# A change to a kernel

A Trainium2 kernel in raw Bass. Each change is traced through the code before it is run; then its result is given, and at the end why.

## The inputs

From the reference program:

~~~python
kernel_name = 'mk_prb_d1_jaxref_r8_3d9be5'
~~~

The reference program's inputs, by name, type and shape:

~~~text
L0_attn_x: float32 [16, 256, 128]
L0_attn_Wq: float32 [8, 8]
L0_attn_Wk: float32 [8, 8]
L0_attn_Wv: float32 [8, 8]
L0_ffn_gate_w: float32 [128, 16]
L0_ffn_gate_b: float32 [16]
L0_ffn_w1: float32 [16, 128, 176]
L0_ffn_b1: float32 [16, 176]
L0_ffn_w3: float32 [16, 128, 176]
L0_ffn_b3: float32 [16, 176]
L0_ffn_w2: float32 [16, 176, 128]
L0_ffn_b2: float32 [16, 128]
L0_ffn_sw1: float32 [128, 352]
L0_ffn_sb1: float32 [352]
L0_ffn_sw3: float32 [128, 352]
L0_ffn_sb3: float32 [352]
L0_ffn_sw2: float32 [352, 128]
L0_ffn_sb2: float32 [128]
~~~

## The kernel

This version passes the check below. Parts that the changes do not touch are left out, as marked.

~~~python
import concourse.bass as bass
from concourse import mybir
from contextlib import ExitStack
ALU = mybir.AluOpType
ACT = mybir.ActivationFunctionType
AX = mybir.AxisListType
F32 = mybir.dt.float32
BF16 = mybir.dt.bfloat16
I32 = mybir.dt.int32
U32 = mybir.dt.uint32
P = 128
C, T = 16, 256
N = C * T
NT = N // P
# ... lines 15 to 20 stand in the diff
F2 = 2 * F
SF = 352
SCH = [(0, 128), (128, 128), (256, 96)]
NB = len(SCH)
CT = C // (NG // 2)
NS = 80
# ... lines 27 to 32 stand in the diff
K_ID, K_BLK, K_U, K_ONE = 0, 128, 256, 384
K_BO = 512
K_REV = K_BO + H
K_TILE = K_REV + NE
K_TOK = K_TILE + NS
K_TOK2 = K_TOK + NT
K_PAD = K_TOK2 + NT
K_EPS = K_PAD + NS
KW = K_EPS + 2
NY = 2 * N + NS * P
class Chain:
    def __init__(self, eng, sem):
        self.eng, self.sem, self.base, self.n = eng, sem, 0, 0
    def did(self, ins):
        ins.then_inc(self.sem, 1)
        self.n += 1
    def sync(self, ins=None):
        if ins is not None:
            self.did(ins)
        self.eng.wait_ge(self.sem, self.base + self.n)
    def turn(self, start, it, per):
        self.base, self.n = start + it * per, 0
    def after(self, total):
        self.base, self.n = 0, total
def build(nc, d):
    ctx = ExitStack()
    with ctx:
        def sb(name, shape, dt=F32):
            return ctx.enter_context(nc.sbuf_tensor(name, shape, dt))
        def sem(name):
            return ctx.enter_context(nc.semaphore(name))
        xslot = nc.dram_tensor("xslot", (NS * P, ROW), F32).ap()
# ... lines 65 to 79 stand in the diff
        wbd = sb("wbd", [P, 3, P])
        mbd = sb("mbd", [P, P])
        gw = sb("gw", [P, NE])
        gb = sb("gb", [P, NE])
        sw1 = sb("sw1", [P, SF])
        sw3 = sb("sw3", [P, SF])
        sw2 = sb("sw2", [P, NB, P])
        sbc = sb("sbc", [P, NB, 2])
        fw = sb("fw", [P, NS * ROW])
        fill = fw[:, :].rearrange("p (s r) -> p s r", r=ROW)
        w13 = fw[:, 0:NE * F2]
        w2 = fw[0:FH, NE * F2:NE * (F2 + 2 * P)]
        braw = sb("braw", [P, NBIAS // P])
        bres = sb("bres", [P, NBIAS // P])
        bprt = sb("bprt", [P, 3, NBIAS // P], BF16)
        bsp = sb("bsp", [3, NBIAS], BF16)
        Vb = sb("Vb", [P, C, P])
        lg = sb("lg", [P, NT, NE])
        ex = sb("ex", [P, NT, NE])
        sd = sb("sd", [P, C, 2 * H])
        pr = sb("pr", [P, C, 2 * H])
        at = sb("at", [P, CT, 2, P])
        alt = sb("alt", [P, NT, 2])
        eq = sb("eq", [P, NT, NE])
# ... lines 104 to 113 stand in the diff
        ntl = sb("ntl", [P, NE], I32)
        idx = sb("idx", [P, 2, NT], I32)
        emf = sb("emf", [1, NS])
# ... lines 117 to 123 stand in the diff
        RX = sb("RX", [P, UN, ROW])
        meta = sb("meta", [P, UN, 2])
        prod_w = prod[:].rearrange("p b w -> p (b w)")
        rxT = prod_w[:, 0:2 * P].rearrange("p (b w) -> p b w", b=2)
        sg = prod_w[:, 2 * P:2 * P + 2 * F].rearrange("p (b w) -> p b w", b=2)
        ra = prod_w[:, 2 * P + 2 * F:2 * P + 4 * F].rearrange("p (b w) -> p b w", b=2)
        Qv_w = Qv[:].rearrange("p c e -> p (c e)")
        yb = Qv_w[:, 0:UN * P].rearrange("p (u e) -> p u e", e=P)
        raT = Qv_w[0:FH, UN * P:(UN + 4) * P].rearrange("p (b w) -> p b w", b=2)
        PS = ctx.enter_context(nc.psum_tensor("PS", [P, 8, 512], F32))
# ... lines 134 to 151 stand in the diff
        d_rx = [sem(f"d_rx{u}") for u in range(UN)]
        d_y = [sem(f"d_y{u}") for u in range(UN)]
        r_meta, r_tp, r_xt, r_up, r_sg, r_a, r_at, r_att, r_dn, r_y = (
            sem(n) for n in ("r_meta", "r_tp", "r_xt", "r_up", "r_sg", "r_a", "r_at", "r_att", "r_dn", "r_y"))
        d_yl = [sem(f"d_yl{b}") for b in range(YL)]
        d_o = [sem(f"d_o{b}") for b in range(YL)]
        p_gate = sem("p_gate")
        s_f1, s_f2 = sem("s_f1"), sem("s_f2")
        x_v = d["x"].rearrange("(t p) e -> p t e", p=P)
        out_v = d["out"].rearrange("(t p) e -> p t e", p=P)
        y_v = ydram[0:2 * N, :].rearrange("(p t k) e -> p t k e", t=NT, k=2)
        xs_v = xslot.rearrange("(s p) r -> s p r", p=P)
        def j_turn(j, u, ahead):
            return loop_it[0] + (u + ahead) // UN
        loop_it = [None]
        def steps(eng, run, top=None):
            turns = (NS - 4) // UN
            for j in range(-1, 3 + UN):
                run(j, j, True)
            with eng.Fori(1, turns) as it:
                loop_it[0] = it
                if top:
                    top(it)
                for u in range(3, 3 + UN):
                    run(it * UN + u, u, False)
            for j in range(3 + turns * UN, NS + 4):
                run(j, j, True)
        def has(j, fixed):
            return not fixed or 0 <= j < NS
# ... lines 181 to 188 stand in the diff
            sp.dma_start(w2, d["w2"]).then_inc(l_w2, 16)
            for k in range(2):
                for h in range(2):
                    sp.wait_ge(d_sc[k][h], 16 * (NT // 2))
            def load(j, u, turn):
                if turn is not None:
                    sp.wait_ge(r_tp, j - UN + 1)
                    sp.wait_ge(r_meta, j - UN + 1)
                sp.dma_start(RX[:, u, :], xs_v[j]).then_inc(d_rx[u], 16)
            for u in range(UN):
                load(u, u, None)
            with sp.Fori(0, NS // UN - 1) as it:
                for u in range(UN):
                    load((it + 1) * UN + u, u, it)
            for u in range(UN):
                sp.wait_ge(d_y[u], 16 * (NS // UN))
            def fetch(g, b):
                sp.dma_start(yl[:, b], y_v[:, bass.ds(g * GT, GT), :, :]).then_inc(d_yl[b], 16)
            for b in range(YL):
                fetch(b, b)
            with sp.Fori(0, NG // YL - 1) as it:
                for b in range(YL):
                    sp.wait_ge(s_f2, it * YL + b + 1)
                    fetch(it * YL + YL + b, b)
            for b in range(YL):
                sp.wait_ge(d_o[b], 16 * (NG // YL))
        @block.gpsimd
        def _(pool):
# ... lines 217 to 223 stand in the diff
            ch.did(pool.tensor_copy(fill[:, :, P:P + 1].bitcast(I32),
                                    kc[:, K_PAD:K_PAD + NS].bitcast(I32).rearrange("p (s a) -> p s a", a=1)))
            ch.did(pool.tensor_copy(XR[:, :, P:P + 1].bitcast(I32),
                                    kc[:, K_TOK:K_TOK + NT].bitcast(I32).rearrange("p (s a) -> p s a", a=1)))
            ch.sync()
            pool.dma_start(xslot.rearrange("(p s) r -> p (s r)", p=P),
# ... lines 230 to 249 stand in the diff
                        pool.wait_ge(d_sc[0][h], 16 * (NT // 2))
                        ch.sync(pool.tensor_copy(XR[:, half, P:ROW], alt[:, half, :]))
                    for t in range(half.start, half.stop):
                        pool.indirect_dma_start(xslot, bass.IndirectOffsetOnAxis(ap=idx[:, k, t:t + 1], axis=0),
                                                XR[:, t, :], None).then_inc(d_sc[k][h], 16)
            def run(j, u, fixed):
                if has(j + 1, fixed):
                    v = (u + 1) % UN
                    turn = (j + 1) // UN if fixed else None
                    pool.wait_ge(d_rx[v], 16 * (turn + 1) if fixed else j_turn(j, u, 1) * 16 + 16)
                    pool.wait_ge(d_y[v], 16 * turn if fixed else j_turn(j, u, 1) * 16)
                    gate()
                    pool.tensor_copy(meta[:, v, :], RX[:, v, P:ROW]).then_inc(r_meta, 1)
                if has(j - 3, fixed):
                    v = (u - 3) % UN
                    pool.wait_ge(r_y, j - 2)
                    pool.wait_ge(r_meta, j - 2)
                    gate()
                    pool.indirect_dma_start(ydram, bass.IndirectOffsetOnAxis(ap=meta[:, v, 0:1].bitcast(I32), axis=0),
                                            yb[:, v, :], None).then_inc(d_y[v], 16)
            steps(pool, run)
# ... lines 271 to 367 stand in the diff
                    dve.tensor_tensor(sS[0:m, b, c, :], sS[0:m, b, c, :], sG[0:m, b, c, :], ALU.mult).then_inc(s_sm, 1)
            def add_z(g, b):
                dve.wait_ge(s_z, g + 1)
                v = X[:, bass.ds(g * GT, GT), :].rearrange("p t e -> p (t e)")
                dve.tensor_tensor(v, PS[:, 4 + b, :], v, ALU.add).then_inc(s_za, 1)
            def attend(part):
                for k in range(CT):
                    c = part * CT + k
                    prv = pr[:, bass.ds(c, 1), :].rearrange("p a (b h) -> p (a b) h", b=2).rearrange(
                        "p b (h a) -> p b h a", a=1).to_broadcast([P, 2, H, D])
                    vbv = Vb[:, bass.ds(c, 1), :].rearrange("p a (h e) -> p a h e", h=H).to_broadcast([P, 2, H, D])
                    ins = dve.tensor_tensor(at[:, k].rearrange("p b (h e) -> p b h e", h=H), prv, vbv, ALU.mult)
                ins.then_inc(s_at, 1)
# ... lines 381 to 388 stand in the diff
            dve.tensor_tensor(sd[:], psS, mxa.rearrange("p (a r) -> p a r", a=1).to_broadcast([P, C, 2 * H]),
                              ALU.subtract).then_inc(s_ds, 1)
            dve.wait_ge(s_exa, 1)
            asum = se[:, 6:8, :].rearrange("p a e -> p (a e)")
            ch.sync(dve.tensor_reduce(asum, pr[:].rearrange("p c r -> p r c"), AX.X, ALU.add))
            ch.sync(dve.reciprocal(asum, asum))
            ch.sync(dve.tensor_tensor(pr[:], pr[:], asum.rearrange("p (a r) -> p a r", a=1).to_broadcast([P, C, 2 * H]), ALU.mult))
            dve.wait_ge(s_vb, C // GT)
            attend(0)
            dve.wait_ge(s_ax, 1)
            add_z(0, 0)
            add_z(1, 1)
            with dve.Fori(1, NG // 2) as it:
                for b in range(2):
                    gated(it * 2 + b, b)
                attend(it)
                dve.wait_ge(s_ax, it + 1)
                for b in range(2):
                    add_z(it * 2 + b, b)
            def run(j, u, fixed):
                if has(j - 0, fixed):
# ... lines 410 to 412 left out
                    dve.tensor_tensor(ra[:, b, :], sg[:, b, :], PS[:, 2 + b, F:F2], ALU.mult).then_inc(r_a, 1)
                if has(j - 2, fixed):
# ... lines 415 to 421 left out
                    dve.tensor_scalar(yb[:, v, :], PS[:, 6 + b, 0:P], meta[:, v, 1:2], None, ALU.mult).then_inc(r_y, 1)
            steps(dve, run)
            def close(g, b, it, first):
# ... lines 425 to 427 left out
                o = ob[:, b].rearrange("p (t e) -> p t e", t=GT)
                dve.tensor_tensor(o, yl[:, b, :, 0, :], X[:, bass.ds(g * GT, GT), :], ALU.add).then_inc(s_f1, 1)
                dve.wait_ge(s_f1, g + 1)
                dve.tensor_tensor(o, o, yl[:, b, :, 1, :], ALU.add).then_inc(s_f2, 1)
            for b in range(YL):
                close(b, b, 0, True)
            with dve.Fori(1, NG // YL) as it:
                for b in range(YL):
                    close(it * YL + b, b, it, False)
        @block.scalar
        def _(act):
            act.dma_start(braw[:], d["biases"]).then_inc(l_b, 16)
            act.dma_start(kc[:], d["kc"]).then_inc(l_kc, 16)
            act.dma_start(wqk[:].rearrange("p a b -> p (a b)"), d["wqk"]).then_inc(l_ws, 16)
            act.dma_start(gw[:], d["gate_w"]).then_inc(l_ws, 16)
            act.dma_start(gb[:], d["gate_b"].to_broadcast([P, NE])).then_inc(l_ws, 16)
            act.dma_start(sw1[:], d["sw1"]).then_inc(l_sh, 16)
            act.dma_start(sw3[:], d["sw3"]).then_inc(l_sh, 16)
            act.dma_start(sw2[:, 0:2, :], d["sw2"][0:256, :].rearrange("(c p) n -> p c n", p=P)).then_inc(l_sh, 16)
# ... lines 447 to 487 stand in the diff
                               ACT.Copy).then_inc(s_vb, 1)
            act.wait_ge(s_ds, 1)
            act.activation(pr[:].rearrange("p c r -> p (c r)"), sd[:].rearrange("p c r -> p (c r)"), ACT.Exp,
                           scale=float(P) ** -0.5).then_inc(s_exa, 1)
            with act.Fori(1, NG // 2) as it:
                for b in range(2):
                    act.wait_ge(s_z, it * 2 + b - 1)
                    for c in range(NB):
                        gates(it * 2 + b, b, c)
            def run(j, u, fixed):
                if has(j + 1, fixed):
                    b = (u + 1) % 2
                    act.wait_ge(r_tp, j + 2)
                    act.wait_ge(r_up, max(j, 0) if fixed else j)
                    act.activation(rxT[:, b, :], PS[:, b, 0:P], ACT.Copy).then_inc(r_xt, 1)
                if has(j, fixed):
                    b = u % 2
                    act.wait_ge(r_up, j + 1)
                    act.wait_ge(r_a, max(j - 1, 0) if fixed else j - 1)
                    act.activation(sg[:, b, :], PS[:, 2 + b, 0:F], ACT.Silu).then_inc(r_sg, 1)
                if has(j - 1, fixed):
                    b = (u - 1) % 2
                    act.wait_ge(r_at, j)
                    act.wait_ge(r_dn, max(j - 2, 0) if fixed else j - 2)
                    act.activation(raT[:, b, :], PS[0:FH, 4 + b, 0:2 * P], ACT.Copy).then_inc(r_att, 1)
            steps(act, run)
            with act.Fori(0, NG // YL) as it:
                for b in range(YL):
                    g = it * YL + b
                    act.wait_ge(s_f2, g + 1)
# ... lines 518 to 529 stand in the diff
                    ins = pe.transpose(PS[:, g % 2, t * P:(t + 1) * P], XR[:, g * GT + t, 0:P], ident)
                ins.then_inc(s_tp, 1)
# ... lines 532 to 542 stand in the diff
                    ins = pe.matmul(PS[:, 5, (g * GT + t) * H:(g * GT + t + 1) * H], prod[:, g % 2, t * P:(t + 1) * P],
                                    kc[:, K_BO:K_BO + H], start=True, stop=True)
# ... lines 545 to 551 stand in the diff
            def up(g, b, c, first):
                f, m = SCH[c]
                k = (c + b) % 2
                if not first:
                    pe.wait_ge(s_sg, 2 * (g * NB + c) - 2)
                xv = xnT[:, bass.ds(g * GW, GW)]
                pe.matmul(PS[0:m, k, :], sw1[:, f:f + m], xv, start=True, stop=True)
                pe.matmul(PS[0:m, 2 + k, :], sw3[:, f:f + m], xv, start=True, stop=True).then_inc(s_up, 1)
            def down(g, b, first):
                pe.wait_ge(s_sm, g * NB + NB)
                if not first:
                    pe.wait_ge(s_za, g - 1)
                for t in range(GT):
                    zt = PS[:, 4 + b, t * P:(t + 1) * P]
                    pe.matmul(zt, obf[0:3, :], bsp[:, NBIAS - P:NBIAS], start=True, stop=False)
                    for c, (_, m) in enumerate(SCH):
                        ins = pe.matmul(zt, sS[0:m, b, c, t * P:(t + 1) * P], sw2[0:m, c, :], start=False, stop=(c == NB - 1))
# ... lines 569 to 595 stand in the diff
            down(1, 1, True)
            with pe.Fori(1, NG // 2) as it:
                for b in range(2):
                    for c in range(NB):
                        up(it * 2 + b, b, c, False)
                for b in range(2):
                    down(it * 2 + b, b, False)
            pe.wait_ge(l_w13, 16)
            pe.wait_ge(l_w2, 16)
            pe.wait_ge(s_em, 1)
            pe.wait_ge(s_sg, 2 * NG * NB)
            pe.wait_ge(s_za, NG)
            held = [pe.alloc_register(f"expert{v}") for v in range(UN)]
            def read_expert(j, u):
                at = slice(j, j + 1) if isinstance(j, int) else bass.ds(j, 1)
                pe.reg_load(held[u % UN], emi[0:1, at])
            def expert(u):
                return pe.snap(held[u % UN], min_val=0, max_val=NE - 1)
            def run(j, u, fixed):
                if has(j + 1, fixed):
# ... lines 616 to 618 left out
                    pe.transpose(PS[:, b, 0:P], RX[:, v, 0:P], ident).then_inc(r_tp, 1)
                if has(j, fixed):
# ... lines 621 to 624 left out
                    pe.matmul(PS[:, 2 + b, 0:F2], obf[0:3, :], bsp[:, bass.ds(e * F2, F2)], start=True, stop=False)
                    pe.matmul(PS[:, 2 + b, 0:F2], rxT[:, b, :], w13[:, bass.ds(e * F2, F2)], start=False,
# ... lines 627 to 629 left out
                if has(j - 1, fixed):
# ... lines 631 to 633 left out
                    pe.transpose(PS[0:FH, 4 + b, 0:P], ra[:, b, 0:FH], ident)
                    pe.transpose(PS[0:FH, 4 + b, P:2 * P], ra[:, b, FH:F], ident).then_inc(r_at, 1)
                if has(j - 2, fixed):
                    b = u % 2
                    e = expert(u - 2)
                    pe.wait_ge(r_att, j - 1)
                    pe.wait_ge(r_y, max(j - 3, 0) if fixed else j - 3)
                    pe.matmul(PS[:, 6 + b, 0:P], obf[0:3, :], bsp[:, bass.ds(e * P + NE * F2, P)], start=True, stop=False)
                    for k in range(2):
                        ins = pe.matmul(PS[:, 6 + b, 0:P], raT[:, b, k * P:(k + 1) * P],
                                        w2[:, bass.ds(e * 2 * P + k * P, P)], start=False, stop=(k == 1))
                    ins.then_inc(r_dn, 1)
            read_expert(0, 0)
            steps(pe, run)
def constants():
    import numpy as np
    k = np.zeros((P, KW), np.float32)
# ... lines 651 to 657 stand in the diff
    k[:, K_TILE:K_TILE + NS] = np.arange(NS)
    kb = k.view(np.int32)
    kb[:, K_TOK:K_TOK + NT] = (i * NT + np.arange(NT)[None, :]) * 2
    kb[:, K_TOK2:K_TOK2 + NT] = kb[:, K_TOK:K_TOK + NT] + 1
    kb[:, K_PAD:K_PAD + NS] = 2 * N + i * NS + np.arange(NS)[None, :]
    k[:, K_EPS] = EPS
    return k
def arrays_of(inp):
    import numpy as np
    a = {n: np.asarray(v) for n, v in inp.items()}
    f = "L0_ffn_"
    w13 = np.concatenate([a[f + "w1"], a[f + "w3"]], axis=2)
    b13 = np.concatenate([a[f + "b1"], a[f + "b3"]], axis=1)
    r = {
        "x": a["L0_attn_x"].reshape(N, P),
        "kc": constants(),
        "wqk": np.concatenate([np.tile(a["L0_attn_Wq"], (H, H)), np.tile(a["L0_attn_Wk"], (H, H)),
                               np.tile(a["L0_attn_Wv"].T, (H, H))], axis=1),
        "gate_w": a[f + "gate_w"], "gate_b": a[f + "gate_b"].reshape(1, NE),
# ... lines 677 to 680 left out
        "w13": w13.transpose(1, 0, 2).reshape(P, NE * F2),
        "w2": a[f + "w2"].reshape(NE, 2, FH, P).transpose(2, 0, 1, 3).reshape(FH, NE * 2 * P),
# ... lines 683 to 689 left out
def kernel(**inputs):
# ... lines 691 to 696 left out
    return r.results[0]["out_0"].reshape(C, T, P)
~~~

## The check

Each version is built for the chip and then run in the instruction-level simulator with its race detector on. The run must end, and the outputs must be finite and agree with the reference within bounds. A version can fail by a data race, a semaphore race, a deadlock, NaN or inf, wrong values, a read of memory that it has not written, or a refusal by the build. The simulator fills memory that was never written with NaN and refuses most reads of bytes that still belong to an earlier tile.

## Change 1, to the kernel above

~~~diff
--- before.py
+++ after.py
@@ -15,6 +15,10 @@
 GT = 4
 NG = NT // GT
 GW = GT * P
+NQ = NG // 2
+QT = 2 * GT
+NPOOL = 1
+HT = NT // 2
 H, D = 16, 8
 NE, F = 16, 176
 FH = F // 2
@@ -27,6 +31,7 @@
 UN = 8
 ROW = P + 2
 YL = 4
+G_BANK = (4, 7)
 EPS = 1e-5
 BIG = 3.0e38
 NBIAS = NE * (F2 + P) + P
@@ -65,15 +70,14 @@
         ydram = nc.dram_tensor("ydram", (NY, P), F32).ap()
         bdram = nc.dram_tensor("bdram", (3, NBIAS), BF16).ap()
         kc = sb("kc", [P, KW])
-        ubf = sb("ubf", [P, P], BF16)
+        lbf = sb("lbf", [P, P], BF16)
         obf = sb("obf", [P, P], BF16)
         X = sb("X", [P, NT, P])
         XR = sb("XR", [P, NT, ROW])
         xnT = sb("xnT", [P, N])
         prod = sb("prod", [P, 2, GW])
-        yS = sb("yS", [P, 2, GW])
         st = sb("st", [P, NT, 6])
-        mv = sb("mv", [P, 3, NT])
+        mv = sb("mv", [P, NT, 2])
         rstd = sb("rstd", [P, NT])
         xsum = sb("xsum", [P, C])
         wqk = sb("wqk", [P, 3, P])
@@ -104,10 +108,9 @@
         lg2 = sb("lg2", [P, NT, NE])
         m1 = sb("m1", [P, NT, NE])
         m2 = sb("m2", [P, NT, NE])
-        mbf = sb("mbf", [P, NT, NE], BF16)
-        tj = sb("tj", [P, NE, NT])
-        gj = sb("gj", [P, NE, NT])
-        one = sb("one", [P, NE * NT])
+        mbf = sb("mbf", [P, NE, NT], BF16)
+        cum = sb("cum", [P, NE, NT], BF16)
+        keep = sb("keep", [P, NE, NT])
         slot = sb("slot", [P, NT, NE])
         sm = sb("sm", [P, 8, NT])
         se = sb("se", [P, 8, NE])
@@ -117,7 +120,7 @@
         emi = sb("emi", [1, NS], I32)
         sS = sb("sS", [P, 2, NB, GW])
         sG = sb("sG", [P, 2, NB, GW])
-        ecmp = Vb[0:1].rearrange("p c e -> p (c e)")[:, 0:NS * NE].rearrange("p (s e) -> p s e", e=NE)
+        ecmp = sb("ecmp", [1, NS, NE])
         Qv = sb("Qv", [P, C, P])
         yl = XR[:].rearrange("p t r -> p (t r)")[:, 0:YL * 2 * GW].rearrange("p (b t k e) -> p b t k e", b=YL, k=2, e=P)
         ob = sS[:].rearrange("p b c w -> p (b c w)")[:, 0:YL * GW].rearrange("p (b w) -> p b w", b=YL)
@@ -134,18 +137,21 @@
         MX, MX2, R1, R2, SUM, CW1, CW2 = range(7)
         NEX, TLF, PIN, BAS, OFF = range(5)
         ident = kc[:, K_ID:K_ID + P]
-        rev_b = kc[:, K_REV:K_REV + NE].rearrange("p (a e) -> p a e", a=1).to_broadcast([P, NT, NE])
+        rev_b = kc[:, K_REV:K_REV + NE].rearrange("p (a e) -> p a e", a=1).to_broadcast([P, HT, NE])
         def over_e(col):
-            return col.rearrange("p (t a) -> p t a", a=1).to_broadcast([P, NT, NE])
+            return col.rearrange("p (t a) -> p t a", a=1).to_broadcast([P, HT, NE])
+        def norm_tiles(g, mine):
+            cut = (g + 1) * GT - (NPOOL if g >= 2 else 0)
+            return range(cut, (g + 1) * GT) if mine else range(g * GT, cut)
         l_x = [sem(f"l_x{g}") for g in range(NG // 2)]
         l_kc, l_ws, l_sh, l_w13, l_w2, l_b = (sem(n) for n in ("l_kc", "l_ws", "l_sh", "l_w13", "l_w2", "l_b"))
         cd, ca, cp = sem("cd"), sem("ca"), sem("cp")
-        k_bf, k_wbd, k_mbd, k_bprt = sem("k_bf"), sem("k_wbd"), sem("k_mbd"), sem("k_bprt")
+        k_bf, k_wbd, k_mbd, k_bprt, k_keep = (sem(n) for n in ("k_bf", "k_wbd", "k_mbd", "k_bprt", "k_keep"))
         d_bst, d_bld, d_fill = sem("d_bst"), sem("d_bld"), sem("d_fill")
-        s_st, s_var, s_std, s_xn, s_tp, s_xt = (sem(n) for n in ("s_st", "s_var", "s_std", "s_xn", "s_tp", "s_xt"))
-        s_gl, s_y, s_ye, s_pr, s_sc = (sem(n) for n in ("s_gl", "s_y", "s_ye", "s_pr", "s_sc"))
+        s_var, s_std, s_rs, s_xn, s_xp, s_tp, s_xt = (sem(n) for n in ("s_var", "s_std", "s_rs", "s_xn", "s_xp", "s_tp", "s_xt"))
+        s_gl, s_y, s_pr, s_sc = (sem(n) for n in ("s_gl", "s_y", "s_pr", "s_sc"))
         s_lg, s_dl, s_ds, s_exg, s_exa, s_q, s_v, s_vb = (sem(n) for n in ("s_lg", "s_dl", "s_ds", "s_exg", "s_exa", "s_q", "s_v", "s_vb"))
-        s_m, s_rk, s_em, s_idx, s_cw = (sem(n) for n in ("s_m", "s_rk", "s_em", "s_idx", "s_cw"))
+        s_cum, s_tot, s_rk, s_em, s_idx, s_cw = (sem(n) for n in ("s_cum", "s_tot", "s_rk", "s_em", "s_idx", "s_cw"))
         s_up, s_sg, s_sm, s_z, s_za = (sem(n) for n in ("s_up", "s_sg", "s_sm", "s_z", "s_za"))
         s_at, s_ax = sem("s_at"), sem("s_ax")
         d_sc = [[sem(f"d_sc{k}{h}") for h in range(2)] for k in range(2)]
@@ -181,8 +187,8 @@
         block = ctx.enter_context(nc.Block())
         @block.sync
         def _(sp):
-            for g in range(NG // 2):
-                two = slice(2 * g * GT, 2 * (g + 1) * GT)
+            for g in range(NQ):
+                two = slice(g * QT, (g + 1) * QT)
                 sp.dma_start(X[:, two, :], x_v[:, two, :]).then_inc(l_x[g], 16)
             sp.wait_ge(d_fill, 16)
             sp.dma_start(w13, d["w13"]).then_inc(l_w13, 16)
@@ -217,7 +223,7 @@
             ch = Chain(pool, cp)
             def gate():
                 pool.sem_inc(p_gate, 1)
-            pool.memset(one[:], 1.0)
+            pool.memset(keep[:], 1.0)
             ch.did(pool.memset(fw[:, :], 0.0))
             pool.wait_ge(l_kc, 16)
             ch.sync()
@@ -230,20 +236,25 @@
                            fw[:, :]).then_inc(d_fill, 16)
             ch.did(pool.tensor_copy(alt[:, :, 0:1].bitcast(I32),
                                     kc[:, K_TOK2:K_TOK2 + NT].bitcast(I32).rearrange("p (s a) -> p s a", a=1)))
+            def norm(g):
+                if norm_tiles(g, 1):
+                    pool.wait_ge(s_rs, g // 2 + 1)
+                    for t in norm_tiles(g, 1):
+                        ins = pool.tensor_scalar(XR[:, t, 0:P], X[:, t, :], mv[:, t, 0:1], rstd[:, t:t + 1],
+                                                 ALU.subtract, ALU.mult)
+                    ins.then_inc(s_xp, 1)
             for g in range(NG):
-                pool.wait_ge(s_ye, g + 1)
-                if g >= 2:
-                    pool.wait_ge(s_sc, g - 1)
-                pool.tensor_tensor(prod[:, g % 2, :], yS[:, g % 2, :], xnT[:, g * GW:(g + 1) * GW], ALU.mult).then_inc(s_pr, 1)
-                if g == 0:
-                    pool.wait_ge(s_xt, 2 * NG)
-                    pool.wait_ge(k_wbd, 1)
-                    pool.tensor_tensor(Qv[:], xsum[:].rearrange("p (c a) -> p c a", a=1).to_broadcast([P, C, P]),
-                                       wbd[:, 2:3, :].to_broadcast([P, C, P]), ALU.mult).then_inc(s_q, 1)
+                norm(g)
+            ch.sync(pool.memset(keep[:, :, 0:1], 0.0))
+            pool.sem_inc(k_keep, 1)
+            pool.wait_ge(s_xt, 2 * NG)
+            pool.wait_ge(k_wbd, 1)
+            pool.tensor_tensor(Qv[:], xsum[:].rearrange("p (c a) -> p c a", a=1).to_broadcast([P, C, P]),
+                               wbd[:, 2:3, :].to_broadcast([P, C, P]), ALU.mult).then_inc(s_q, 1)
             pool.wait_ge(d_fill, 16)
-            pool.wait_ge(s_idx, 2)
-            pool.wait_ge(s_cw, 2)
             for k in range(2):
+                pool.wait_ge(s_idx, k + 1)
+                pool.wait_ge(s_cw, 2 * k + 2)
                 for h in range(2):
                     half = slice(h * NT // 2, (h + 1) * NT // 2)
                     if k == 1:
@@ -271,97 +282,97 @@
         @block.vector
         def _(dve):
             ch = Chain(dve, cd)
-            dve.wait_ge(l_b, 16)
-            ch.sync(dve.tensor_copy(bprt[:, 0, :], braw[:]))
-            ch.sync(dve.tensor_tensor(bres[:], braw[:], bprt[:, 0, :], ALU.subtract))
-            ch.sync(dve.tensor_copy(bprt[:, 1, :], bres[:]))
-            ch.sync(dve.tensor_tensor(bres[:], bres[:], bprt[:, 1, :], ALU.subtract))
-            dve.tensor_copy(bprt[:, 2, :], bres[:]).then_inc(k_bprt, 1)
+            def stats(q):
+                dve.wait_ge(l_x[q], 16)
+                for t in range(q * QT, (q + 1) * QT):
+                    ins = dve.bn_stats(st[:, t, :], X[:, t, :])
+                ch.sync(ins)
+                for t in range(q * QT, (q + 1) * QT):
+                    ins = dve.bn_aggr(mv[:, t, :], st[:, t, :])
+                ins.then_inc(s_var, 1)
+            def invert(q):
+                dve.wait_ge(s_std, q + 1)
+                v = rstd[:, q * QT:(q + 1) * QT]
+                dve.reciprocal(v, v).then_inc(s_rs, 1)
+            def norm(g):
+                dve.wait_ge(s_rs, g // 2 + 1)
+                for t in norm_tiles(g, 0):
+                    ins = dve.tensor_scalar(XR[:, t, 0:P], X[:, t, :], mv[:, t, 0:1], rstd[:, t:t + 1],
+                                            ALU.subtract, ALU.mult)
+                ins.then_inc(s_xn, 1)
+            psS = PS[:, 5, :].rearrange("p (c r) -> p c r", c=C)
+            def pick(half, logits, mx, r, m):
+                ch.sync(dve.tensor_reduce(sm[:, mx, half], logits[:, half], AX.X, ALU.max))
+                ch.sync(dve.tensor_tensor(eq[:, half], logits[:, half], over_e(sm[:, mx, half]), ALU.is_equal))
+                ch.sync(dve.tensor_tensor(eq[:, half], eq[:, half], rev_b, ALU.mult))
+                ch.sync(dve.tensor_reduce(sm[:, r, half], eq[:, half], AX.X, ALU.max))
+                ch.sync(dve.tensor_tensor(m[:, half], over_e(sm[:, r, half]), rev_b, ALU.is_equal))
+            def choose(h):
+                half = slice(h * HT, (h + 1) * HT)
+                dve.wait_ge(s_gl, (h + 1) * NG // 2)
+                ch.sync(dve.tensor_tensor(lg[:, half], PS[:, G_BANK[h], 0:HT * NE].rearrange("p (t e) -> p t e", e=NE),
+                                          gb[:].rearrange("p (a e) -> p a e", a=1).to_broadcast([P, HT, NE]), ALU.add))
+                pick(half, lg, MX, R1, m1)
+                dve.tensor_tensor(ex[:, half], lg[:, half], over_e(sm[:, MX, half]), ALU.subtract).then_inc(s_dl, 1)
+                ch.sync(dve.scalar_tensor_tensor(out=lg2[:, half].rearrange("p t e -> p (t e)"),
+                                                 in0=m1[:, half].rearrange("p t e -> p (t e)"), scalar=-BIG,
+                                                 in1=lg[:, half].rearrange("p t e -> p (t e)"), op0=ALU.mult, op1=ALU.add))
+                pick(half, lg2, MX2, R2, m2)
+                ch.did(dve.tensor_tensor(mbf[:].rearrange("p e t -> p t e")[:, half], m1[:, half], m2[:, half], ALU.add))
+            def weigh(h):
+                half = slice(h * HT, (h + 1) * HT)
+                dve.wait_ge(s_exg, h + 1)
+                ch.did(dve.tensor_reduce(sm[:, SUM, half], ex[:, half], AX.X, ALU.add))
+                ch.sync(dve.tensor_tensor(eq[:, half], ex[:, half], m2[:, half], ALU.mult))
+                ch.did(dve.tensor_reduce(sm[:, CW2, half], eq[:, half], AX.X, ALU.add))
+                ch.sync(dve.reciprocal(sm[:, CW1, half], sm[:, SUM, half]))
+                dve.tensor_copy(XR[:, half, P + 1:P + 2], sm[:, CW1, half].rearrange("p (t a) -> p t a", a=1)).then_inc(s_cw, 1)
+                dve.tensor_tensor(alt[:, half, 1:2], sm[:, CW2, half].rearrange("p (t a) -> p t a", a=1),
+                                  sm[:, CW1, half].rearrange("p (t a) -> p t a", a=1), ALU.mult).then_inc(s_cw, 1)
+            stats(0)
+            invert(0)
+            norm(0)
+            stats(1)
+            norm(1)
+            invert(1)
+            norm(2)
+            stats(2)
+            norm(3)
+            invert(2)
+            dve.wait_ge(l_ws, 48)
             dve.wait_ge(l_kc, 16)
-            dve.tensor_copy(ubf[:], kc[:, K_U:K_U + P])
-            dve.tensor_copy(obf[:], kc[:, K_ONE:K_ONE + P]).then_inc(k_bf, 1)
-            for t in range(NT):
-                if t % (2 * GT) == 0:
-                    dve.wait_ge(l_x[t // (2 * GT)], 16)
-                ins = dve.bn_stats(st[:, t, :], X[:, t, :])
-            ins.then_inc(s_st, 1)
-            dve.wait_ge(s_st, 1)
-            me, mo, ve, vo = (st[:, :, k] for k in (1, 4, 2, 5))
-            mean, var, dm = mv[:, 0, :], mv[:, 1, :], mv[:, 2, :]
-            ch.did(dve.tensor_tensor(dm, me, mo, ALU.subtract))
-            ch.did(dve.tensor_tensor(mean, me, mo, ALU.add))
-            ch.sync(dve.tensor_tensor(var, ve, vo, ALU.add))
-            ch.did(dve.tensor_tensor(dm, dm, dm, ALU.mult))
-            ch.did(dve.tensor_scalar(mean, mean, 0.5, None, ALU.mult))
-            ch.sync(dve.tensor_scalar(var, var, 1.0 / P, None, ALU.mult))
-            dve.scalar_tensor_tensor(out=var, in0=dm, scalar=0.25, in1=var, op0=ALU.mult, op1=ALU.add).then_inc(s_var, 1)
-            dve.wait_ge(l_ws, 48)
             dve.tensor_tensor(wbd[:], wqk[:], kc[:, K_BLK:K_BLK + P].rearrange("p (a b) -> p a b", a=1)
                               .to_broadcast([P, 3, P]), ALU.mult).then_inc(k_wbd, 1)
-            dve.wait_ge(s_std, 1)
-            ch.sync(dve.reciprocal(rstd[:], rstd[:]))
-            def norm(g):
-                for t in range(g * GT, (g + 1) * GT):
-                    ins = dve.tensor_scalar(XR[:, t, 0:P], X[:, t, :], mean[:, t:t + 1], rstd[:, t:t + 1],
-                                            ALU.subtract, ALU.mult)
-                ins.then_inc(s_xn, 1)
-            for g in range(NG):
-                norm(g)
-            dve.wait_ge(s_gl, NG)
-            psL = PS[:, 4, :].rearrange("p (t e) -> p t e", e=NE)
-            psS = PS[:, 5, :].rearrange("p (c r) -> p c r", c=C)
-            dve.tensor_tensor(lg[:], psL, gb[:].rearrange("p (a e) -> p a e", a=1).to_broadcast([P, NT, NE]),
-                              ALU.add).then_inc(s_lg, 1)
-            dve.wait_ge(s_lg, 1)
-            ch.sync(dve.tensor_reduce(sm[:, MX, :], lg[:], AX.X, ALU.max))
-            dve.tensor_tensor(ex[:], lg[:], over_e(sm[:, MX, :]), ALU.subtract).then_inc(s_dl, 1)
-            def pick(logits, mx, r, m):
-                ch.sync(dve.tensor_tensor(eq[:], logits[:], over_e(sm[:, mx, :]), ALU.is_equal))
-                ch.sync(dve.tensor_tensor(eq[:], eq[:], rev_b, ALU.mult))
-                ch.sync(dve.tensor_reduce(sm[:, r, :], eq[:], AX.X, ALU.max))
-                ch.sync(dve.tensor_tensor(m[:], over_e(sm[:, r, :]), rev_b, ALU.is_equal))
-            pick(lg, MX, R1, m1)
-            ch.sync(dve.scalar_tensor_tensor(out=lg2[:].rearrange("p t e -> p (t e)"), in0=m1[:].rearrange("p t e -> p (t e)"),
-                                             scalar=-BIG, in1=lg[:].rearrange("p t e -> p (t e)"), op0=ALU.mult, op1=ALU.add))
-            ch.sync(dve.tensor_reduce(sm[:, MX2, :], lg2[:], AX.X, ALU.max))
-            pick(lg2, MX2, R2, m2)
-            dve.tensor_tensor(mbf[:], m1[:], m2[:], ALU.add).then_inc(s_m, 1)
-            dve.wait_ge(s_exg, 1)
-            ch.did(dve.tensor_reduce(sm[:, SUM, :], ex[:], AX.X, ALU.add))
-            ch.sync(dve.tensor_tensor(eq[:], ex[:], m2[:], ALU.mult))
-            ch.did(dve.tensor_reduce(sm[:, CW2, :], eq[:], AX.X, ALU.add))
-            ch.sync(dve.reciprocal(sm[:, CW1, :], sm[:, SUM, :]))
-            ch.did(dve.tensor_tensor(sm[:, CW2, :], sm[:, CW2, :], sm[:, CW1, :], ALU.mult))
-            dve.tensor_copy(XR[:, :, P + 1:P + 2], sm[:, CW1, :].rearrange("p (t a) -> p t a", a=1)).then_inc(s_cw, 1)
+            dve.tensor_copy(lbf[:], kc[:, K_U:K_U + P])
+            dve.tensor_copy(obf[:], kc[:, K_ONE:K_ONE + P]).then_inc(k_bf, 1)
+            norm(4)
+            stats(3)
+            norm(5)
+            invert(3)
+            norm(6)
+            norm(7)
+            choose(0)
+            weigh(0)
+            choose(1)
             ch.sync()
-            dve.tensor_copy(alt[:, :, 1:2], sm[:, CW2, :].rearrange("p (t a) -> p t a", a=1)).then_inc(s_cw, 1)
-            dve.wait_ge(s_rk, 1)
-            ch.sync(dve.tensor_copy(tj[:], PS[:, 7, :].rearrange("p (t e) -> p e t", e=NE)))
-            tjf, gjf = tj[:].rearrange("p e t -> p (e t)"), gj[:].rearrange("p e t -> p (e t)")
-            ch.did(dve.tensor_tensor_scan(gjf, one[:], tjf, 0.0, ALU.mult, ALU.add))
-            ch.sync(dve.tensor_reduce(se[:, NEX, :], tj[:], AX.X, ALU.add))
-            ch.did(dve.tensor_tensor(gj[:], gj[:], tj[:], ALU.subtract))
-            ch.sync(dve.tensor_scalar(ntl[:], se[:, NEX, :], 127.0, None, ALU.add))
+            dve.wait_ge(k_keep, 1)
+            dve.tensor_tensor_scan(cum[:].rearrange("p e t -> p (e t)"), keep[:].rearrange("p e t -> p (e t)"),
+                                   mbf[:].rearrange("p e t -> p (e t)"), 0.0, ALU.mult, ALU.add).then_inc(s_cum, 1)
+            weigh(1)
+            dve.wait_ge(s_tot, 1)
+            ch.sync(dve.tensor_scalar(ntl[:], PS[:, 7, 0:NE], 127.0, None, ALU.add))
             ch.sync(dve.tensor_scalar(ntl[:], ntl[:], 7, None, ALU.arith_shift_right))
             ch.sync(dve.tensor_copy(se[:, TLF, :], ntl[:]))
-            ch.sync(dve.tensor_tensor_scan(se[:, PIN, :], one[:, 0:NE], se[:, TLF, :], 0.0, ALU.mult, ALU.add))
+            ch.sync(dve.tensor_tensor_scan(se[:, PIN, :], kc[:, K_ONE:K_ONE + NE], se[:, TLF, :], 0.0, ALU.mult, ALU.add))
             ch.sync(dve.tensor_tensor(se[:, BAS, :], se[:, PIN, :], se[:, TLF, :], ALU.subtract))
-            ch.sync(dve.scalar_tensor_tensor(out=se[:, OFF, :], in0=se[:, BAS, :], scalar=float(P),
-                                             in1=gj[:, :, 0], op0=ALU.mult, op1=ALU.subtract))
-            ch.sync(dve.tensor_tensor(slot[:], gj[:].rearrange("p e t -> p t e"),
+            ch.sync(dve.tensor_scalar(se[:, OFF, :], se[:, BAS, :], float(P), None, ALU.mult))
+            dve.wait_ge(s_rk, 1)
+            ch.sync(dve.tensor_tensor(slot[:], PS[:, 4, :].rearrange("p (e t) -> p t e", e=NE),
                                       se[:, OFF:OFF + 1, :].to_broadcast([P, NT, NE]), ALU.add))
-            ch.sync(dve.tensor_tensor(slot[:], slot[:], PS[:, 4, :].rearrange("p (t e) -> p t e", e=NE), ALU.add))
-            ch.did(dve.tensor_tensor(eq[:], slot[:], m1[:], ALU.mult))
-            ch.sync(dve.tensor_tensor(lg2[:], slot[:], m2[:], ALU.mult))
-            ch.did(dve.tensor_reduce(sm[:, R1, :], eq[:], AX.X, ALU.add))
-            ch.sync(dve.tensor_reduce(sm[:, R2, :], lg2[:], AX.X, ALU.add))
-            dve.tensor_copy(idx[:, 0, :], sm[:, R1, :]).then_inc(s_idx, 1)
-            dve.tensor_copy(idx[:, 1, :], sm[:, R2, :]).then_inc(s_idx, 1)
-            ch.sync(dve.tensor_tensor(
-                ecmp, kc[0:1, K_TILE:K_TILE + NS].rearrange("p (s a) -> p s a", a=1).to_broadcast([1, NS, NE]),
-                se[0:1, PIN:PIN + 1, :].to_broadcast([1, NS, NE]), ALU.is_ge))
-            ch.sync(dve.tensor_reduce(emf[:], ecmp, AX.X, ALU.add))
-            dve.tensor_scalar(emi[:], emf[:], float(NE - 1), None, ALU.min).then_inc(s_em, 1)
+            for k, (m, r) in enumerate(((m1, R1), (m2, R2))):
+                ch.sync(dve.tensor_tensor(eq[:], slot[:], m[:], ALU.mult))
+                ch.sync(dve.tensor_reduce(sm[:, r, :], eq[:], AX.X, ALU.add))
+                dve.tensor_copy(idx[:, k, :], sm[:, r, :]).then_inc(s_idx, 1)
             def gated(g, b):
                 for c, (_, m) in enumerate(SCH):
                     dve.wait_ge(s_sg, 2 * (g * NB + c) + 2)
@@ -381,8 +392,27 @@
                 dve.wait_ge(s_at, part + 1)
                 xv = X[:, bass.ds(part * CT * 2, CT * 2), :].rearrange("p t e -> p (t e)")
                 dve.tensor_tensor(xv, xv, at[:].rearrange("p k b e -> p (k b e)"), ALU.add).then_inc(s_ax, 1)
+            def product(g):
+                dve.wait_ge(s_y, g + 1)
+                if g >= 2:
+                    dve.wait_ge(s_sc, g - 1)
+                dve.tensor_tensor(prod[:, g % 2, :], PS[:, 6 + g % 2, :], xnT[:, g * GW:(g + 1) * GW], ALU.mult).then_inc(s_pr, 1)
             gated(0, 0)
+            product(0)
             gated(1, 1)
+            dve.wait_ge(l_b, 16)
+            ch.sync(dve.tensor_copy(bprt[:, 0, :], braw[:]))
+            ch.sync(dve.tensor_tensor(bres[:], braw[:], bprt[:, 0, :], ALU.subtract))
+            ch.sync(dve.tensor_copy(bprt[:, 1, :], bres[:]))
+            ch.sync(dve.tensor_tensor(bres[:], bres[:], bprt[:, 1, :], ALU.subtract))
+            dve.tensor_copy(bprt[:, 2, :], bres[:]).then_inc(k_bprt, 1)
+            for g in range(1, NG):
+                product(g)
+            ch.sync(dve.tensor_tensor(
+                ecmp[:], kc[0:1, K_TILE:K_TILE + NS].rearrange("p (s a) -> p s a", a=1).to_broadcast([1, NS, NE]),
+                se[0:1, PIN:PIN + 1, :].to_broadcast([1, NS, NE]), ALU.is_ge))
+            ch.sync(dve.tensor_reduce(emf[:], ecmp[:], AX.X, ALU.add))
+            dve.tensor_scalar(emi[:], emf[:], float(NE - 1), None, ALU.min).then_inc(s_em, 1)
             dve.wait_ge(s_sc, NG)
             mxa = se[:, 6:8, :].rearrange("p a e -> p (a e)")
             ch.sync(dve.tensor_reduce(mxa, psS.rearrange("p c r -> p r c"), AX.X, ALU.max))
@@ -447,41 +477,40 @@
             act.dma_start(sw2[0:96, 2, :], d["sw2"][256:SF, :]).then_inc(l_sh, 16)
             act.dma_start(sbc[:, 0:2, :], d["sb_a"]).then_inc(l_sh, 16)
             act.dma_start(sbc[0:96, 2:3, :], d["sb_b"]).then_inc(l_sh, 16)
-            act.wait_ge(k_bprt, 1)
-            for k in range(3):
-                act.dma_start(bdram[k].rearrange("(p w) -> p w", p=P), bprt[:, k, :]).then_inc(d_bst, 16)
-            act.wait_ge(d_bst, 48)
-            act.dma_start(bsp[:], bdram).then_inc(d_bld, 16)
-            act.wait_ge(s_var, 1)
+            def deviation(q):
+                act.wait_ge(s_var, q + 1)
+                act.activation(rstd[:, q * QT:(q + 1) * QT], mv[:, q * QT:(q + 1) * QT, 1], ACT.Sqrt,
+                               bias=kc[:, K_EPS:K_EPS + 1]).then_inc(s_std, 1)
             act.wait_ge(l_kc, 16)
-            act.activation(rstd[:], mv[:, 1, :], ACT.Sqrt,
-                           bias=kc[:, K_EPS:K_EPS + 1]).then_inc(s_std, 1)
-            act.wait_ge(k_mbd, 1)
-            act.activation(mbd[:], PS[:, 6, 0:P], ACT.Copy).then_inc(k_mbd, 1)
+            deviation(0)
             for g in range(NG):
+                if g % 2 == 0 and g // 2 + 1 < NQ:
+                    deviation(g // 2 + 1)
                 act.wait_ge(s_tp, g + 1)
                 for k in range(2):
                     act.activation(xnT[:, g * GW + k * T:g * GW + (k + 1) * T], PS[:, g % 2, k * T:(k + 1) * T],
                                    ACT.Copy, accum_out=xsum[:, 2 * g + k:2 * g + k + 1]).then_inc(s_xt, 1)
+                if g == NG // 2:
+                    act.wait_ge(k_mbd, 1)
+                    act.activation(mbd[:], PS[:, 6, 0:P], ACT.Copy).then_inc(k_mbd, 1)
             act.wait_ge(l_sh, 96)
-            def out_y(g):
-                act.wait_ge(s_y, g + 1)
-                if g >= 2:
-                    act.wait_ge(s_pr, g - 1)
-                act.activation(yS[:, g % 2, :], PS[:, 6, :], ACT.Copy).then_inc(s_ye, 1)
             def gates(g, b, c):
                 m = SCH[c][1]
                 k = (c + b) % 2
                 act.wait_ge(s_up, g * NB + c + 1)
                 act.activation(sS[0:m, b, c, :], PS[0:m, k, :], ACT.Silu, bias=sbc[0:m, c, 0:1]).then_inc(s_sg, 1)
                 act.activation(sG[0:m, b, c, :], PS[0:m, 2 + k, :], ACT.Identity, bias=sbc[0:m, c, 1:2]).then_inc(s_sg, 1)
-            out_y(0)
-            act.wait_ge(s_dl, 1)
-            act.activation(ex[:].rearrange("p t e -> p (t e)"), ex[:].rearrange("p t e -> p (t e)"), ACT.Exp).then_inc(s_exg, 1)
+            for h in range(2):
+                act.wait_ge(s_dl, h + 1)
+                v = ex[:, h * HT:(h + 1) * HT, :].rearrange("p t e -> p (t e)")
+                act.activation(v, v, ACT.Exp).then_inc(s_exg, 1)
             for n in range(2 * NB):
                 gates(n // NB, n // NB, n % NB)
-                out_y(n + 1)
-            out_y(7)
+            act.wait_ge(k_bprt, 1)
+            for k in range(3):
+                act.dma_start(bdram[k].rearrange("(p w) -> p w", p=P), bprt[:, k, :]).then_inc(d_bst, 16)
+            act.wait_ge(d_bst, 48)
+            act.dma_start(bsp[:], bdram).then_inc(d_bld, 16)
             for q in range(C // GT):
                 act.wait_ge(s_v, q + 1)
                 act.activation(Vb[:, GT * q:GT * q + GT, :].rearrange("p c e -> p (c e)"), PS[:, 6, :],
@@ -518,12 +547,11 @@
                     act.dma_start(out_v[:, bass.ds(g * GT, GT), :], ob[:, b, :].rearrange("p (t e) -> p t e", t=GT)).then_inc(d_o[b], 16)
         @block.tensor
         def _(pe):
-            pe.wait_ge(k_wbd, 1)
-            pe.matmul(PS[:, 6, 0:P], wbd[:, 0, :], wbd[:, 1, :], start=True, stop=True).then_inc(k_mbd, 1)
-            pe.wait_ge(l_ws, 48)
-            pe.wait_ge(k_mbd, 2)
+            pe.wait_ge(l_kc, 16)
             def turn(g):
                 pe.wait_ge(s_xn, g + 1)
+                if norm_tiles(g, 1):
+                    pe.wait_ge(s_xp, g - 1)
                 if g >= 2:
                     pe.wait_ge(s_xt, 2 * g - 2)
                 for t in range(GT):
@@ -532,11 +560,13 @@
             def logits(g):
                 pe.wait_ge(s_xt, 2 * g + 2)
                 for t in range(g * GT, (g + 1) * GT):
-                    ins = pe.matmul(PS[:, 4, t * NE:(t + 1) * NE], xnT[:, t * P:(t + 1) * P], gw[:], start=True, stop=True)
+                    k = t % HT
+                    ins = pe.matmul(PS[:, G_BANK[t // HT], k * NE:(k + 1) * NE], xnT[:, t * P:(t + 1) * P], gw[:], start=True, stop=True)
                 ins.then_inc(s_gl, 1)
             def project(g):
-                pe.wait_ge(s_ye, g)
-                pe.matmul(PS[:, 6, :], mbd[:], xnT[:, g * GW:(g + 1) * GW], start=True, stop=True).then_inc(s_y, 1)
+                if g >= 2:
+                    pe.wait_ge(s_pr, g - 1)
+                pe.matmul(PS[:, 6 + g % 2, :], mbd[:], xnT[:, g * GW:(g + 1) * GW], start=True, stop=True).then_inc(s_y, 1)
             def scores(g):
                 pe.wait_ge(s_pr, g + 1)
                 for t in range(GT):
@@ -545,7 +575,7 @@
                 ins.then_inc(s_sc, 1)
             def values(q):
                 pe.wait_ge(s_q, 1)
-                pe.wait_ge(s_ye, NG)
+                pe.wait_ge(s_pr, NG)
                 pe.wait_ge(s_vb, q)
                 pe.matmul(PS[:, 6, :], kc[:, K_ONE:K_ONE + P], Qv[:, GT * q:GT * q + GT, :].rearrange("p c e -> p (c e)"),
                           start=True, stop=True).then_inc(s_v, 1)
@@ -569,27 +599,32 @@
                 ins.then_inc(s_z, 1)
             turn(0)
             turn(1)
+            pe.wait_ge(l_ws, 48)
             for g in range(NG):
                 logits(g)
+                if g == NG // 2 - 1:
+                    pe.wait_ge(k_wbd, 1)
+                    pe.matmul(PS[:, 6, 0:P], wbd[:, 0, :], wbd[:, 1, :], start=True, stop=True).then_inc(k_mbd, 1)
                 if g + 2 < NG:
                     turn(g + 2)
-            project(0)
             pe.wait_ge(l_sh, 96)
             for n in range(2 * NB):
-                if n == NB:
+                if n == 4:
                     pe.wait_ge(k_bf, 1)
-                    pe.wait_ge(s_m, 1)
-                    mk = mbf[:].rearrange("p t e -> p (t e)")
-                    pe.matmul(PS[:, 4, :], ubf[:], mk, start=True, stop=True)
-                    pe.matmul(PS[:, 7, :], obf[:], mk, start=True, stop=True).then_inc(s_rk, 1)
+                    pe.wait_ge(s_cum, 1)
+                    pe.matmul(PS[:, 7, 0:NE], obf[:], cum[:, :, NT - 1], start=True, stop=True).then_inc(s_tot, 1)
+                    pe.matmul(PS[:, 4, :], lbf[:], mbf[:].rearrange("p e t -> p (e t)"), start=True, stop=False)
+                    pe.matmul(PS[:, 4, :], obf[:], cum[:].rearrange("p e t -> p (e t)"), start=False, stop=True).then_inc(s_rk, 1)
                 up(n // NB, n // NB, n % NB, n < 2)
-                scores(n)
-                project(n + 1)
-            scores(NG - 2)
-            project(NG - 1)
+            pe.wait_ge(k_mbd, 2)
+            pe.wait_ge(s_idx, 1)
+            project(0)
+            for g in range(NG):
+                if g + 1 < NG:
+                    project(g + 1)
+                scores(g)
             pe.wait_ge(d_bld, 16)
             down(0, 0, True)
-            scores(NG - 1)
             for q in range(C // GT):
                 values(q)
             pe.wait_ge(s_ds, 1)
@@ -651,7 +686,7 @@
     i, j = np.arange(P)[:, None], np.arange(P)[None, :]
     k[:, K_ID:K_ID + P] = i == j
     k[:, K_BLK:K_BLK + P] = i // D == j // D
-    k[:, K_U:K_U + P] = i < j
+    k[:, K_U:K_U + P] = -1.0 * (i >= j)
     k[:, K_ONE:K_ONE + P] = 1
     k[:, K_BO:K_BO + H] = i // D == np.arange(H)[None, :]
     k[:, K_REV:K_REV + NE] = NE - np.arange(NE)
~~~

### Trace

1. Hunks in order.
 - Constants: NQ=4, QT=8, HT=16, NPOOL=1, G_BANK=(4,7), with NT=32 and NG=8.
 - Buffers: ubf→lbf; yS, tj, gj and one removed; mv becomes [P,NT,2]; mbf becomes [P,NE,NT]; cum, keep and a private ecmp are new.
 - Helpers and semaphores: over_e and rev_b narrow to HT; norm_tiles; k_keep, s_rs, s_xp, s_cum and s_tot are new; s_st, s_ye and s_m are gone.
 - Pool: a share of norm, keep, later waits for scatter.
 - DVE: statistics by quarter, choose/weigh by half, a segmented scan, product out of PSUM, later bias split and s_em.
 - ACT: deviation by quarter, exp by half, bias DMAs moved.
 - PE: logits in banks 4 and 7, mbd in bank 6 after logits(3), totals in bank 7, ranks in bank 4, project alternating between 6 and 7.
 - Constants: K_U becomes -(i>=j).

2. Statistics. `stats(q)` waits `l_x[q]`, syncs the last bn_stats and then runs bn_aggr, whose last one raises s_var. mv holds mean at 0 and variance at 1; `deviation` reads column 1 and adds EPS through kc after `act.wait_ge(l_kc, 16)`. `invert` waits s_std q+1 and raises s_rs. Each norm waits `s_rs, g // 2 + 1`, so both rstd and mv are complete. The Trainium skill does not describe bn_aggr; its operands have the usual six-in, two-out shape.

3. Does the quarter pipeline deadlock? DVE runs stats0, invert0, norm0, stats1, norm1, invert1. invert1 needs s_std=2; ACT issues deviation(1) at g=0 before its s_tp wait, needing only s_var=2. deviation(2) stands at g=2 and needs s_tp=1 and 2 earlier, from norm0 and norm1, plus stats2; all precede invert2. deviation(3) stands at g=4, needing turn(3) and s_var=4. turn(3) needs norm3 and `s_xp` 2, and Pool's norm(3) needs s_rs=2, raised by invert1. No cycle.

4. Split norm counts. For g=0,1, `cut` equals (g+1)*GT, so Pool's range is empty and false. For g=2 DVE takes tiles 8..10 and Pool takes 11; s_xp becomes 1 and PE waits g-1=1. For g=7 Pool takes 31, s_xp becomes 6 and PE waits 6. Pool's tensor_scalar uses only SBUF operands, and the pointer scalars are both fp32. The XR bytes are disjoint by tile, and columns P and P+1 are untouched.

5. mbd. PE's matmul follows logits(3) and `k_wbd`; DVE raises k_wbd after invert2, before norm4. ACT copies at g=4 after s_tp=5; turn(4) stands ahead of the mbd matmul on PE, needing norm4. PE later waits `k_mbd, 2` before project(0) overwrites bank 6. turn(5) needs norm5, which comes after stats3; invert3 needs the deviation(3) of ACT's g=4, which is before its k_mbd wait. This proceeds.

6. Logits by half. Tiles 0..15 fill bank 4 columns 0..255; tiles 16..31 fill bank 7. `choose(0)` waits s_gl=4 and `choose(1)` waits 8. PE writing bank 7 beside DVE reading bank 4 is a different bank. The slices give [P,16,16] against broadcasts of the same shape.

7. Could the exp halves lock? ACT waits s_dl=1, raises s_exg=1, then waits s_dl=2. DVE's weigh(0) needs only s_exg=1 and choose(1) follows. PE's up(2) waits s_sg=2, which needs the second exp; choose(1) does not need PE beyond s_gl=8, already issued. Closed by the order of `weigh(0)` and `choose(1)`.

8. Scan. keep is 1 everywhere and 0 at t=0 for each expert; state = keep*state + mbf restarts every 32 elements. The memset to 0 is synced before `pool.sem_inc(k_keep, 1)`, so the sequencer increment follows completion. `ch.sync()` completes mbf, whose write was only `did`. cum reaches at most 32, exact in bf16. The skill names no rule against a bf16 output here; the fp32 first operand with bf16 second is converted on read.

9. Ranks. lbf[k,m] is -1 for k>=m. Bank 4 gets sum over all p' of cum[p',e,t] minus sum over p'>=p of mask[p',e,t]: all tokens at earlier t plus those with p'<p at t. That is a zero-based, unique rank. The group is start=True then start=False over the same 512 columns, so it accumulates. Totals come from `cum[:, :, NT - 1]`, column sums up to 4096 in fp32. The slot is rank + BAS*128, read as "p (e t) -> p t e", matching mbf's layout. Tiles ceil(n/128) come from the +127 and shift by 7. Values agree with the old formula apart from order inside an expert, which the scatter tolerates as token ids travel with rows.

10. Banks 4 and 7. PE writes them after s_cum, after choose(0) and choose(1) read and synced. Bank 7 totals are read into ntl before s_idx, and project(1) stands after `pe.wait_ge(s_idx, 1)`. The slot read of bank 4 also precedes s_idx=1, so down(0,0) into bank 4 is ordered.

11. Scatter waits. s_cw now totals 4. At k=0 Pool waits only s_cw=2, yet h=1 reads XR column P+1 written by weigh(1) at increment 3. Is it ordered? `s_idx` 1 comes from a DVE instruction after weigh(1), behind several `ch.sync` waits; VectorE's queue is strict FIFO, and the ranked instructions sit behind waits on the cd count reached by later DVE completions. So s_idx=1 covers it. At k=1 s_cw=4 covers alt, whose column 0 was covered by `ch.sync(pool.memset(keep...))`.

12. Products. product(0) waits s_y=1. PE issues project(0), project(1), scores(0), project(2) after s_pr=1, scores(1), project(3) after s_pr=2. Bank 6 is rewritten only after product(0) read it. product(2) waits s_sc=1 for prod slot 0. At g=7, product waits s_sc=6, and scores(5) precedes it. The DVE input from PSUM is single. values waits `s_pr, NG`, replacing s_ye, before reusing bank 6.

13. Does the moved bias split stall? DVE does it after gated(1,1), which needs s_sg=12; ACT gives that before waiting k_bprt. PE needs d_bld only after all scores, and DVE's products do not wait for it. s_em is raised after the product loop; PE waits for it much later. obf is set through `k_bf` at n=4.

14. ecmp is now 80*16*4 = 5120 bytes; with cum 1024 and keep 2048 added against yS 4096 and one, tj, gj 6144 removed, space falls. PIN sits in se row 2, while the later mxa writes rows 6 and 7, so the compare reads it intact. X, read by Pool's norm, is overwritten by DVE only after PE's s_xp waits lead to s_z and s_at. Removed names have no printed use left; lines left out cannot be checked.

15. Weighing: no fault emerged. The riskiest new access is the k=0 scatter of XR's second half under s_cw=2, closed by `pool.wait_ge(s_idx, k + 1)`. Residual risk lies in the bf16 scan output and bn_aggr acceptance by the build. A pass is forecast.

Verdict before the run: it passes the check (chance of passing: 83 in 100).

### Result

The version passed the check.

## Why change 1 passed

A near version failed with a data race:

~~~text
PsumBankConflict: PSUM bank conflict (core 0): DVE READ(PS) and the earlier PE WRITE(PS) both use PSUM bank 4, partitions 0-31, and nothing orders them: the earlier instruction is PE instruction #45 and engine DVE is only synchronized with PE instructions through #36.
Prior Instruction I-1892 :  PE Matmult out=[dt.float32@PS_set+2352:[[4096, 128], [1, 16]]] in=[dt.float32@gw_set:[[16, 128], [1, 16]], dt.float32@xnT_set+2432:[[4096, 128], [1, 128]]] start_tensor_calc=True stop_tensor_calc=True tile_size=(128, 128) tile_position=(0, 0)  update:S[s_gl]++1
[cut]
~~~

From that version to this one:

~~~diff
--- before.py
+++ after.py
@@ -32,4 +32,5 @@
 ROW = P + 2
 YL = 4
+G_BANK = (4, 7)
 EPS = 1e-5
 BIG = 3.0e38
@@ -310,5 +311,5 @@
                 half = slice(h * HT, (h + 1) * HT)
                 dve.wait_ge(s_gl, (h + 1) * NG // 2)
-                ch.sync(dve.tensor_tensor(lg[:, half], PS[:, 4, :].rearrange("p (t e) -> p t e", e=NE)[:, half],
+                ch.sync(dve.tensor_tensor(lg[:, half], PS[:, G_BANK[h], 0:HT * NE].rearrange("p (t e) -> p t e", e=NE),
                                           gb[:].rearrange("p (a e) -> p a e", a=1).to_broadcast([P, HT, NE]), ALU.add))
                 pick(half, lg, MX, R1, m1)
@@ -560,5 +561,6 @@
                 pe.wait_ge(s_xt, 2 * g + 2)
                 for t in range(g * GT, (g + 1) * GT):
-                    ins = pe.matmul(PS[:, 4, t * NE:(t + 1) * NE], xnT[:, t * P:(t + 1) * P], gw[:], start=True, stop=True)
+                    k = t % HT
+                    ins = pe.matmul(PS[:, G_BANK[t // HT], k * NE:(k + 1) * NE], xnT[:, t * P:(t + 1) * P], gw[:], start=True, stop=True)
                 ins.then_inc(s_gl, 1)
             def project(g):
~~~

The change lets DVE read the first half of the logits while PE may still be writing the second half. `choose(0)` waits only for `s_gl` 4, that is, logits(0) to logits(3). PE then goes on to logits(4) with no wait on DVE's read. `PS[:, G_BANK[t // HT], k * NE:(k + 1) * NE]` keeps the halves apart: tiles 0 to 15 go to bank 4 and tiles 16 to 31 to bank 7. `choose(1)` reads bank 7 only after `s_gl` 8.

The near version kept all logits in bank 4 at `t * NE`. The blamed write is at `PS_set+2352`. Bank 4 starts at element 2048, and 304 / 16 = 19; `xnT_set+2432` is 19 * 128. So it is tile 19, the last of logits(4). The DVE read is likely the one at the head of `choose(0)`, since the message does not name its instruction. Its columns are disjoint from tile 19, yet the message counts the bank and partitions.

The deciding rule comes from the message and from the Trainium skill's PSUM page: two engines in one bank and 32-partition quadrant need an order, even at disjoint columns. On a chip that overlap can raise `PSUM_COLLISION` and give wrong data (not run).

The later writes to both banks stand behind `pe.wait_ge(s_cum, 1)`, which follows both reads.

The trace in hindsight. The forecast was right. Step 6 decided it: it split tiles 0 to 15 and 16 to 31 over banks 4 and 7 and noted that PE's write and DVE's read meet different banks. Step 10 closed the reuse of both banks. Step 15 ranked the scatter under `s_cw` 2 as riskiest, where the near run points at the banks. One clause is false: step 9 says that the order inside an expert differs from the old formula, yet both count the tokens of earlier tiles and then the lower partitions of the same tile, so the slots are the same; the forecast does not rest on it. The pass settles two doubts left open as to the build: the bf16 scan output and `bn_aggr`. Step 11 rests on an inference that the `s_cw` 3 write is complete by `s_idx` 1; the checker accepted it, the chip is not run. Step 14 left unseen lines open.

To carry over. When a change lets one engine read the first half of a PSUM result while TensorE still writes the second, check that the halves lie in different banks, or in different 32-partition quadrants, or that a wait separates them; disjoint columns are not enough.
